# A change to a kernel

A Trainium2 kernel in raw Bass. Each change is traced through the code before it is run; then its result is given, and at the end why.

## The inputs

From the reference program:

~~~python
kernel_name = 'mk_conv_seq_d4_conv_nchw256_r2_3ae6a3'
~~~

The reference program's inputs, by name, type and shape:

~~~text
x: float32 [4, 128, 96, 96]
L0_conv_mag_w: float32 [128, 128]
L0_conv_mag_b: float32 [128]
L0_conv_phase_w: float32 [256, 256]
L0_conv_phase_b: float32 [256]
L0_conv_mag_gamma: float32 [128]
L0_conv_mag_beta: float32 [128]
L0_conv_mag_mean: float32 [128]
L0_conv_mag_var: float32 [128]
L0_conv_phase_gamma: float32 [256]
L0_conv_phase_beta: float32 [256]
L0_conv_phase_mean: float32 [256]
L0_conv_phase_var: float32 [256]
L0_conv_alpha: float32 [1]
L1_conv_cv1_w: float32 [64, 128]
L1_conv_cv1_b: float32 [64]
L1_conv_scale_w: float32 [1, 64, 1, 1]
L1_conv_in_proj_w: float32 [128, 64]
L1_conv_conv_w: float32 [64, 1, 3, 3]
L1_conv_conv_b: float32 [64]
L1_conv_x_proj_w: float32 [4, 10, 64]
L1_conv_dt_w: float32 [4, 64, 8]
L1_conv_dt_b: float32 [4, 64]
L1_conv_A_logs: float32 [256, 1]
L1_conv_Ds: float32 [256]
L1_conv_ln_g: float32 [64]
L1_conv_ln_b: float32 [64]
L1_conv_out_proj_w: float32 [64, 64]
L1_conv_cv2_w: float32 [128, 64]
L1_conv_cv2_b: float32 [128]
L2_conv_cpe1_w: float32 [128, 1, 3, 3]
L2_conv_cpe1_b: float32 [128]
L2_conv_n1_g: float32 [128]
L2_conv_n1_b: float32 [128]
L2_conv_inproj_w: float32 [128, 128]
L2_conv_inproj_b: float32 [128]
L2_conv_actproj_w: float32 [128, 128]
L2_conv_actproj_b: float32 [128]
L2_conv_dwc_w: float32 [128, 1, 3, 3]
L2_conv_dwc_b: float32 [128]
L2_conv_qk_w: float32 [128, 256]
L2_conv_qk_b: float32 [256]
L2_conv_lepe_w: float32 [128, 1, 3, 3]
L2_conv_lepe_b: float32 [128]
L2_conv_outproj_w: float32 [128, 128]
L2_conv_outproj_b: float32 [128]
L2_conv_cpe2_w: float32 [128, 1, 3, 3]
L2_conv_cpe2_b: float32 [128]
L2_conv_n2_g: float32 [128]
L2_conv_n2_b: float32 [128]
L2_conv_fc1_w: float32 [128, 512]
L2_conv_fc1_b: float32 [512]
L2_conv_fc2_w: float32 [512, 128]
L2_conv_fc2_b: float32 [128]
L3_conv_weight: float32 [128, 128, 3, 3]
~~~

## The kernel

This version passes the check below. Parts that the changes do not touch are left out, as marked.

~~~python
from contextlib import ExitStack
import numpy as np
import concourse.bass as bass
from concourse import mybir
F32 = mybir.dt.float32
BF16 = mybir.dt.bfloat16
ACT = mybir.ActivationFunctionType
ALU = mybir.AluOpType
ds = bass.ds
P = 128
CM = 64
ROWS = 8
HALF = ROWS // 2
BANK = 512
CREDIT = 3
QUERY = 6
AHEAD = 6
HEADS = 8
RANK = 8
EPS = 1e-5
TAPS = [(0, 0), (0, -1), (0, 1), (-1, 0), (1, 0), (-1, -1), (-1, 1), (1, -1), (1, 1)]
# ... lines 22 to 32 stand in the diff
    deepest = max(lag for lag, _ in stages)
    def step(t, parity, whole):
        for lag, stage in stages:
            if whole or 0 <= t - lag < count:
                stage(t - lag, (parity - lag) % 2)
    start = min(deepest + 1, count)
    pairs = 0 if unrolled else (count - 1 - start) // 2
    for t in range(start):
        step(t, t % 2, False)
    if pairs >= 2:
        with eng.Fori(0, pairs, 1) as k:
            for u in range(2):
                step(2 * k + (start + u), (start + u) % 2, True)
        start += 2 * pairs
    for t in range(start, count + deepest):
        step(t, t % 2, False)
def chained(eng, count, stages):
    deepest = max(lag for lag, _ in stages)
    def step(t):
        for lag, stage in stages:
            if 0 <= t - lag < 2 * count:
                stage((t - lag) // count, (t - lag) % count, (t - lag) % 2)
    for t in range(deepest + 2):
        step(t)
    for sweep, (start, stop) in enumerate(((deepest + 2, count), (count + deepest + 2, 2 * count))):
        pairs = (stop - start) // 2
        if pairs >= 2:
            with eng.Fori(0, pairs, 1) as k:
                for u in range(2):
                    for lag, stage in stages:
                        stage(sweep, 2 * k + (start + u - lag - sweep * count), (start + u - lag) % 2)
            start += 2 * pairs
        for t in range(start, stop + deepest + (2 if sweep == 0 else 0)):
            step(t)
def overlapped(eng, count, runs, static=()):
    def blocks(t):
        return [[t - start - lag for lag, _ in stages] for start, stages in runs]
    def active(t):
        found = []
        for n, bs in enumerate(blocks(t)):
            if any(0 <= b < count for b in bs):
                if n in static or not all(1 <= b <= count - 2 for b in bs):
                    return None
                found.append(n)
        return found
    stop = max(start + max(lag for lag, _ in stages) for start, stages in runs) + count
    t = 0
    while t < stop:
        inside, pairs = active(t), 0
        while inside and t + 2 * pairs + 1 < stop and active(t + 2 * pairs) == inside == active(t + 2 * pairs + 1):
            pairs += 1
        if pairs >= 2:
            with eng.Fori(0, pairs, 1) as k:
                for u in range(2):
                    for n in inside:
                        start, stages = runs[n]
                        for lag, stage in stages:
                            stage(2 * k + (t + u - start - lag), (t + u - start - lag) % 2)
            t += 2 * pairs
            continue
        for bs, (start, stages) in zip(blocks(t), runs):
            for b, (lag, stage) in zip(bs, stages):
                if 0 <= b < count:
                    stage(b, b % 2)
        t += 1
def build(nc, t, out):
    B, _, S, _ = t["x"].shape
    NB = S // ROWS
    N = S * S
    BLK = ROWS * S
    HC = HALF * S
# ... lines 104 to 117 left out
    with ctx:
# ... lines 119 to 145 left out
        def mat(name, cols=P, rows=P, dt=F32):
            names[name] = sb("m_" + name, [rows, cols], dt)
            return names[name]
        ident = mat("ident")
        cen128 = mat("cen128")
        avg128 = mat("avg128")
        avg64 = mat("avg64")
# ... lines 153 to 157 left out
        same_half = mat("same_half")
# ... lines 159 to 162 left out
        cen64 = mat("cen64", CM)
# ... lines 164 to 178 left out
        groups = {"fc1_b": 4, "taps": 36, "l1taps": 6, "l1_D": 4, "fc1_o": 4, "q_bs": 4, "q_b1": 2, "q_nb": 2}
        at, width = {}, 0
        for name in HOST_COLS + CHIP_COLS:
            at[name] = width
            width += groups[name] if name in groups else 1
        host_width = at[CHIP_COLS[0]]
        cols = sb("cols", [P, width])
        def col(name, n=0, rows=slice(0, P)):
            return cols[rows, at[name] + n:at[name] + n + 1]
# ... lines 188 to 199 left out
        def signal(name, owner):
            s = sem(name)
            block_signals.append((s, owner))
# ... lines 203 to 220 left out
        for d in "fr":
            c_sets.append({k: signal(f"c{d}_{k}", o) for k, o in (
# ... lines 223 to 269 left out
        f2_z = signal("f2_z", "a")
        f2_num = signal("f2_num", "p")
        f2_phiz = signal("f2_phiz", "v")
        f2_centre = signal("f2_centre", "a")
        f2_conv = signal("f2_conv", "p")
        f2_lepe = signal("f2_lepe", "v")
        f2_ta = signal("f2_ta", "g")
        f2_out = signal("f2_out", "p")
        f2_t2 = signal("f2_t2", "v")
        f2_tab = [sem(f"f2_tab{n}") for n in range(2)]
        v_stored = sem("v_stored")
        x_stored = [sem(f"x_stored{n}") for n in range(2)]
        x_shifted = [sem(f"x_shifted{n}") for n in range(2)]
        ti_stored = [sem(f"ti_stored{n}") for n in range(2)]
        ti_shifted = [sem(f"ti_shifted{n}") for n in range(2)]
        shift_begun = sem("shift_begun")
        rows_seen = sem("rows_seen")
        side_taps = sem("side_taps")
        v_shifted = [sem(f"v_shifted{n}") for n in range(2)]
        g_fc1 = signal("g_fc1", "p")
        g_gelu = signal("g_gelu", "a")
        g_fc2 = signal("g_fc2", "p")
        g_x3 = signal("g_x3", "v")
        g_tap7 = signal("g_tap7", "v")
        g_t = signal("g_t", "v")
        g_yc = signal("g_yc", "p")
        g_sq = signal("g_sq", "a")
        g_var = signal("g_var", "p")
        g_log = signal("g_log", "a")
        g_rstd = signal("g_rstd", "a")
        g_tn = signal("g_tn", "v")
        g_sign = signal("g_sign", "a")
        h_mm = signal("h_mm", "p")
        h_scale = signal("h_scale", "a")
        h_store = [sem(f"h_store{n}") for n in range(2)]
        borders = sem("borders")
        tap_done = [sem(f"tap_done{n}") for n in range(CHAIN)]
        l0_steps = sem("l0_steps")
        l0_join = sem("l0_join")
        setup_steps = sem("setup_steps")
        def credit(eng, owner):
            for s, o in block_signals:
                if o == owner:
                    eng.sem_inc(s, CREDIT * (4 if s is g_fc1 or s is g_gelu else 1))
            for n, s in enumerate(tap_done):
                if owner == ("a" if n == 0 else "v"):
                    eng.sem_inc(s, CREDIT)
        def all_done(eng, i, *signals):
            eng.wait_ge(ready, 1)
            for s in signals:
                k = 4 if s is g_fc1 or s is g_gelu else 1
                eng.wait_ge(s, i * (NB * k) + (NB + CREDIT) * k)
        G_ALL = (g_fc1, g_gelu, g_fc2, g_x3, g_sign)
        rhs_l1 = R[0][0:CM, 0:2 * CM]
        cv1 = R[0][0:CM, 256:384]
        opj2 = R[0][0:CM, 384:512]
        cv2T = R[0][0:CM, 512:640]
        cv2Ts = R[0][0:CM, 640:768]
        xp_r = R[1][0:RANK, 0:4 * P]
        dt_r = R[1][0:RANK, 512:512 + 4 * P]
        bc_r = R[1][0:2, 1024:1024 + 4 * P]
        half_ones = R[1][0:2, 1536:1664]
        ones_row = R[1][0:1, 1664:1792]
        kb_row = R[1][0:1, 1792:1920]
        w3_nat = R[2][:, 0:9 * P]
        w3_T = R[2][:, 9 * P:18 * P]
        reptaps = {c: R[3][:, 12 * n:12 * n + 12] for n, c in enumerate(shifted)}
        shift_mask = R[3][:, 64:96]
        raw_in = R[3][:, 128:256]
# ... lines 339 to 345 stand in the diff
            (rhs_l1, t["inprojT"]),
            (cv1, t["cv1_w"]), (opj2[:, 0:64], t["out_proj"]), (opj2[:, 64:128], t["out_proj"]), (cv2T, t["cv2T"]),
            (raw_in, t["inproj_w"]), (raw_act, t["actproj_w"]), (raw_fc1, t["fc1_w"]),
            (fc2[:, :].rearrange("p (j o) -> p j o", j=4), t["fc2_w"].rearrange("(j p) o -> p j o", p=P)),
            (w_q[:, :], t["qk_w"][:, 0:P]), (w_k[:, :], t["qk_w"][:, P:2 * P]),
            (w_out[:, :], t["outproj_w"]), (kb_row, t["kb_row"]), (half_ones, t["c_half"]),
            (w3_nat, t["w3_nat"]), (w3_T, t["w3_T"]),
            (cols[:, 0:host_width], t["cols"]),
        ]
        for j in range(2):
# ... lines 356 to 361 stand in the diff
                loads.append((reptaps[conv][32 * q:32 * q + 32, :].rearrange("c (j w) -> c j w", j=4),
                              t["cols"].rearrange("(j c) n -> c j n", j=4)[:, :, c0:c0 + 3]))
        below = slice(at["l1taps"] + 3, at["l1taps"] + 6)
        late_loads = [(cols[CM:P, below], t["cols"][0:CM, below])]
        for k in range(4):
            lo, hi = P * k + CM * (k % 2), P * k + CM * (k % 2) + CM
            late_loads.append((xp_r[:, lo:hi], t["x_proj"][k, 0:RANK, :]))
            late_loads.append((dt_r[:, lo:hi], t["dt_wT"][k]))
        for sweep in range(2):
            for half in range(2):
                for what in range(2):
                    c0 = P * (2 * sweep + what) + CM * half
                    late_loads.append((bc_r[half:half + 1, c0:c0 + CM],
                                       t["x_proj"][2 * sweep + half, RANK + what:RANK + what + 1, :]))
        def by_row(ap):
            return ap.rearrange("p (r w) -> p r w", w=S)
        def is_first(b):
            return isinstance(b, int) and b == 0
        def following(b):
            return b if isinstance(b, int) and b == NB - 1 else b + 1
        def kcs(p):
            return R[3][:, (2 + 2 * p) * BLK:(4 + 2 * p) * BLK].rearrange("p (n c) -> p n c", n=NT)
        def tok_table(p, which):
            v = region_tile(3, 6 + p).rearrange("p (s n j) -> p s n j", s=2, n=NT)[:, which]
            return v.unsqueeze(3).broadcast_to((P, NT, CM, 2))
        def by_pairs(ap):
            return ap.rearrange("p n (j e) -> p n j e", e=2)
        def by_tile(ap):
            return ap.rearrange("p (n c) -> p n c", n=NT)
        def signs():
            return R[0][:, :].bitcast(BF16)[:, SP * SP:2 * SP * SP].rearrange("p (h w) -> p h w", w=SP)
        def pad_rows(k, b, parts, up=0):
            return padded(k)[parts, ds(ROWS * b + (1 - up), ROWS), 1:1 + S].rearrange("p (a r) w -> p a r w", a=2)
        def token_psum(p):
            v = psum[:, 5 - 3 * p:8 - 3 * p, :].rearrange("p a c -> p (a c)")[:, 0:NT * 2 * P]
            return v.rearrange("p (n c) -> p n c", c=2 * P)
        def shifted_rows(p):
            return work[:, 6 * BLK + p * REP:6 * BLK + (p + 1) * REP]
        def quarter(n):
            return R[2][:, n * QUARTER:(n + 1) * QUARTER]
        x_tile = [region_tile(2, p) for p in range(2)]
        pair_sum = [R[2][:, (8 + 2 * p) * QUARTER:(10 + 2 * p) * QUARTER] for p in range(2)]
        quad_sum = [quarter(12 + p) for p in range(2)]
        low_pos = [quarter(14 + p) for p in range(2)]
        low_wide = [R[2][:, (16 + 2 * p) * QUARTER:(18 + 2 * p) * QUARTER] for p in range(2)]
        high = [R[2][:, 5 * BLK + p * 9 * S:5 * BLK + (p + 1) * 9 * S].rearrange("p (r w) -> p r w", w=S)
                for p in range(2)]
        hs_pos = [R[2][:, (30 + 4 * p) * QUARTER:(34 + 4 * p) * QUARTER] for p in range(2)]
        hs_neg = [R[2][:, (38 + 4 * p) * QUARTER:(42 + 4 * p) * QUARTER] for p in range(2)]
        low_neg = [quarter(46 + p) for p in range(2)]
        out_low = R[2][:, 48 * QUARTER:50 * QUARTER]
        def scanned(eng, i, sweep, key, b, back):
            if sweep == 1 and isinstance(b, int) and b < back:
                eng.wait_ge(c_sets[0][key], done(i, NB - back + b))
            else:
                eng.wait_ge(c_sets[sweep][key], done(i, b - back))
        def sweep_block(sweep, b):
            return b if sweep == 0 else b * (-1) + (NB - 1)
        block = ctx.enter_context(nc.Block())
        @block.sync
        def _(sp):
            for dst, src in loads:
                sp.dma_start(dst, src).then_inc(setup_loaded, 16)
            sp.wait_ge(setup_vec, 1)
            sp.wait_ge(setup_loaded, 16 * len(loads))
            for dst, src in late_loads:
                sp.dma_start(dst, src).then_inc(late_loaded, 16)
            for p in range(2):
                sp.sem_inc(h_store[p], 16)
# ... lines 431 to 580 left out
        def _(a):
            credit(a, "a")
            a.wait_ge(setup_loaded, 16 * len(loads))
            a.wait_ge(setup_vec, 2)
            a.activation(col("root"), col("mag_var"), ACT.Sqrt, bias=col("eps"))
            a.activation(col("root2"), col("ph_var"), ACT.Sqrt, bias=col("eps"))
            a.activation(w3[:, :], w3_T, ACT.Sign)
            a.activation(w3_nat, w3_nat, ACT.Abs, accum_out=col("w3_s"))
            a.activation(col("l1_A0"), col("l1_A0"), ACT.Exp)
            a.activation(col("l1_A1"), col("l1_A1"), ACT.Exp).then_inc(setup_act, 1)
# ... lines 591 to 602 left out
            def silu_z(i):
                def stage(b, p):
# ... lines 605 to 607 left out
                    for half, up in ((slice(0, CM), 0), (slice(CM, P), 1)):
                        a.activation(pad_rows(3, b, half, up=up), rows_of(pair(3))[0:CM], ACT.Identity,
# ... lines 610 to 615 left out
            def scale_out(i, bank):
                def stage(b, p):
                    a.wait_ge(h_mm, done(i, b))
                    a.wait_ge(h_store[p], landed(i, b, p))
                    a.activation(halves(tile(p)), pair(bank(p)), ACT.Copy, scale=col("w3_s")).then_inc(h_scale, 1)
                return stage
            def conv_run(i):
                def silu_u(b, p):
                    a.wait_ge(b_mm, done(i, b))
                    a.activation(halves(flat(2, b)[0:CM]), pair(2 * p)[0:CM], ACT.Silu, bias=col("l1_cb", rows=slice(0, CM)))
                    turned = R[2][CM:P, 0:N].rearrange("p (w h) -> p h w", h=S)[:, ds(ROWS * b, ROWS), :]
                    a.activation(turned.rearrange("p (a r) w -> p a r w", a=2), rows_of(pair(2 * p))[CM:P], ACT.Silu,
                                 bias=col("l1_cb", rows=slice(CM, P))).then_inc(b_act, 1)
                return [(3, silu_u)]
            def middle(i, following_runs):
                def soft(sweep, b, p):
# ... lines 632 to 640 left out
                    a.activation(tile(p), tile(p), ACT.Ln, bias=col("one")).then_inc(c["log"], 1)
# ... lines 642 to 659 left out
                def root(b, p):
                    a.wait_ge(d_var, done(i, b))
                    a.activation(tile(p)[:, 0:HC], psum[:, 4, 0:HC], ACT.Ln, bias=col("eps")).then_inc(d_log, 1)
# ... lines 663 to 666 left out
                norm_run = [(0, turned), (2, root), (1, squares)]
# ... lines 668 to 678 left out
                def root(b, p):
                    a.wait_ge(e1["var"], done(i, b))
                    a.activation(halves(tile(2 + p)), pair(6), ACT.Ln, bias=col("eps")).then_inc(e1["log"], 1)
# ... lines 682 to 690 left out
                cpe1_run = [(0, cpe1_centre), (3, root), (2, squares)]
                def silu_act(b, p):
                    a.wait_ge(e2_mm, done(i, b))
                    a.activation(halves(flat(2, b)), pair(0), ACT.Silu, bias=col("act_o")).then_inc(e2_act, 1)
# ... lines 695 to 721 left out
                def query_exp(b, p):
                    a.wait_ge(f2_q, done(i, b))
                    a.wait_ge(f2_phi, done(i, b - 2))
                    for j in range(2):
                        last = a.activation(region_tile(3, 8 + p)[:, HC * j:HC * (j + 1)], psum[:, QUERY + j, 0:HC], ACT.Relu,
                                            scale=-1.0, bias=col("q_nb", j))
# ... lines 728 to 733 left out
                def reciprocal(b, p):
                    a.wait_ge(f2_den, done(i, b))
                    a.activation(pair(2), pair(2), ACT.Ln, bias=col("tiny")).then_inc(f2_log, 1)
# ... lines 737 to 750 left out
                def g_root(b, p):
                    a.preload_act_table_set("natural_log_exp_and_others")
                    a.wait_ge(g_var, done(i, b))
                    a.activation(halves(tile(2 + p)), pair(6), ACT.Ln, bias=col("eps")).then_inc(g_log, 1)
# ... lines 755 to 776 left out
        def _(pe):
            credit(pe, "p")
            pe.wait_ge(setup_vec, 3)
            pe.wait_ge(setup_loaded, 16 * len(loads))
# ... lines 781 to 789 left out
            pe.matmul(psum[:, 3, 0:1], rhs_l1, col("l1_cv1b", rows=slice(0, CM)), start=True, stop=True)
# ... lines 791 to 796 left out
            def product(bank, terms):
                for s in range(2):
                    for n, (weights, moving) in enumerate(terms):
# ... lines 800 to 808 left out
            def shifted_taps(conv, bank, p, fresh):
                rows = shifted_rows(p).rearrange("p (j r w) -> p j r w", j=4, w=SP)
                for dw in range(3):
                    for j in range(4):
                        for s in range(2):
                            c0, half = P * dw + 32 * j, slice(CM * s, CM * s + CM)
                            last = pe.matmul(psum[32 * j:32 * j + 32, bank + s, 0:HC], shifted[conv][half, c0:c0 + 32],
                                             rows[half, j, :, dw:dw + S], start=(fresh and dw == 0), stop=(dw == 2))
# ... lines 817 to 832 left out
            def l3(i, bank, lag):
                def stage(b, p):
# ... lines 835 to 839 left out
                    for s in range(2):
                        for n, (dh, dw) in enumerate(TAPS):
# ... lines 842 to 847 left out
            def conv_run(i):
                def l1_conv(b, p):
# ... lines 850 to 853 left out
                    for n in range(3):
                        for s in range(2):
                            half = slice(CM * s, CM * s + CM)
                            rows = padded(3)[half, ds(ROWS * b + (2 + (HALF - 1) * s), HALF), n:n + S]
                            pe.matmul(psum[:, 2 * p + s, 0:HC], lower[n][half, :], rows, start=(n == 0), stop=False)
                    pe.wait_ge(b_taps[2], done(i, b))
                    for s in range(2):
                        last = pe.matmul(psum[:, 2 * p + s, 0:HC], same_half[:, :], static(tile(6 + p))(s), start=False,
# ... lines 862 to 864 left out
            def middle(i, following_runs):
# ... lines 866 to 879 left out
                def yc(b, p):
# ... lines 881 to 883 left out
                    for s in range(2):
                        last = pe.matmul(psum[CM * s:CM * s + CM, 2 * p, 0:HC], cen64[:, :], static(tile(4 + p))(s),
                                         start=True, stop=True)
                    last.then_inc(d_yc, 1)
                def var(b, p):
                    pe.wait_ge(d_sq, done(i, b))
                    pe.wait_ge(d_log, done(i, b - 1))
                    pe.matmul(psum[:, 4, 0:HC], avg64[:, :], tile(p)[:, 0:HC], start=True, stop=True).then_inc(d_var, 1)
                def l1_out(b, p):
# ... lines 893 to 895 left out
                    for s in range(2):
                        half = slice(CM * s, CM * s + CM)
                        last = pe.matmul(psum[:, 6 + s, 0:HC], w_l1out[half, :], flat(1, b)[half, 0:HC], start=True, stop=True)
# ... lines 899 to 907 left out
                def centre(b, p):
                    pe.wait_ge(e1["t"], done(i, b))
                    pe.wait_ge(e1["tn"], done(i, b - 2))
                    product(2 + 2 * p, [(cen128, image_rows(1, b))]).then_inc(e1["yc"], 1)
                def var(b, p):
# ... lines 913 to 918 left out
                    product(6, [(avg128, static(tile(2 + p)))]).then_inc(e1["var"], 1)
# ... lines 920 to 938 left out
                def keys(b, p):
# ... lines 940 to 946 left out
                    for n in range(NT):
                        tokens = region_tile(3, p)[:, P * n:P * (n + 1)]
                        pe.matmul(kin[:, n, 0:P], tokens, w_k[:, :], start=True, stop=True)
                        last = pe.transpose(kin[:, n, P:2 * P], tokens, ident[:, :])
# ... lines 951 to 958 left out
                def kv_sum(b, p):
# ... lines 960 to 977 left out
                    for n in range(NT):
# ... lines 979 to 981 left out
                        last = pe.matmul(psum[32 * j:32 * j + 32, 1, 0:P], avg128[:, 0:32],
# ... lines 983 to 989 left out
                pe.matmul(psum[:, 5, 0:P], acc[:, 0:P], ident[:, :], start=True, stop=True)
                pe.matmul(psum[:, 5, P:2 * P], acc[:, P:2 * P], ident[:, :], start=True, stop=True)
                pe.matmul(psum[:, 4, 300:301], acc[:, 2 * P:3 * P], col("part"), start=True, stop=True)\
                    .then_inc(kv_pe, 1)
                pe.wait_ge(kv_vec, i * 4 + 2)
                pe.matmul(psum[:, 0, 0:P], ident[:, :], turned[:, 0:P], start=True, stop=False)
# ... lines 996 to 1008 left out
                def attend(b, p):
                    pe.wait_ge(f2_qc, done(i, b))
                    pe.wait_ge(f2_qs, done(i, b))
                    pe.wait_ge(f2_lepe, done(i, b - 1))
                    pe.sem_inc(shift_begun, 1)
                    for which, weights in enumerate((kv, kv_rot)):
                        for j in range(2):
                            for s in range(2):
                                half = slice(CM * s, CM * s + CM)
                                last = pe.matmul(psum[CM * j:CM * j + CM, 4 + s, 0:HC], weights[half, CM * j:CM * j + CM],
                                                 static(region_tile(3, 4 + 2 * which + p)[half])(j), start=(which == 0),
                                                 stop=False)
                    last.then_inc(f2_num, 1)
                def convolve(b, p):
                    pe.wait_ge(v_shifted[p], i * (32 * NB) + (b * 32 + (64 - 32 * p)))
                    pe.sem_inc(shift_begun, 1)
                    shifted_taps("lepe", 4, p, False).then_inc(f2_conv, 1)
                def project(b, p):
                    pe.wait_ge(f2_ta, done(i, b))
                    pe.wait_ge(f2_t2, done(i, b - 1))
                    product(0, [(w_out, static(tile(2 + p)))]).then_inc(f2_out, 1)
                pipelined(pe, NB, [(2, attend), (2, convolve), (3, project), (0, next_query), (0, denominator)], unrolled=True)
                def g_centre(b, p):
                    pe.wait_ge(g_t, done(i, b))
                    pe.wait_ge(g_tn, done(i, b - 1))
                    product(2, [(cen128, flat_rows(3, b))]).then_inc(g_yc, 1)
                def g_variance(b, p):
                    pe.wait_ge(g_sq, done(i, b))
                    pe.wait_ge(g_log, done(i, b - 1))
                    product(6, [(avg128, static(tile(2 + p)))]).then_inc(g_var, 1)
                def up(j):
                    def stage(b, p):
                        if j == 0:
                            if is_first(b):
                                pe.wait_ge(f2_t2, done(i, NB - 1))
                            pe.wait_ge(g_tn, done(i, b))
                        pe.wait_ge(g_gelu, steps(i, b, 4, 4 * CREDIT + j))
                        product(0, [(fc1[:, P * j:P * (j + 1)], flat_rows(2, b))]).then_inc(g_fc1, 1)
                    return stage
                def down(j):
                    def stage(b, p):
                        if j == 0:
                            pe.wait_ge(g_x3, done(i, b - 1))
                        pe.wait_ge(g_gelu, steps(i, b, 4, 4 * CREDIT + j + 1))
                        for s in range(2):
                            last = pe.matmul(psum[:, 4 + s, 0:HC], fc2[:, P * j:P * (j + 1)], static(tile(4 + j))(s),
                                             start=(j == 0), stop=(j == 3))
                        if j == 3:
                            last.then_inc(g_fc2, 1)
                    return stage
                mlp = [(3, up(0)), (4, down(3)), (3, up(1)), (2, g_centre), (3, up(2)), (2, g_variance),
                       (3, down(0)), (3, up(3)), (3, down(1)), (3, down(2))]
                overlapped(pe, NB, [(0, mlp)] + following_runs, static=(2,))
            overlapped(pe, NB, [(0, [(3, xz(0)), (0, l0(0))]), (NB, conv_run(0))], static=(1,))
            with pe.Fori(0, B - 1, 1) as i:
                middle(i, [(15, [(3, xz(i + 1)), (0, l0(i + 1)), (0, l3(i, lambda p: 5, 1))]), (15 + NB, conv_run(i + 1))])
            middle(B - 1, [])
            pipelined(pe, NB, [(0, l3(B - 1, lambda p: 5 * p, 2))])
        @block.vector
        def _(v):
            credit(v, "v")
            count = [0]
            def link(ins):
                count[0] += 1
                ins.then_inc(setup_steps, 1)
                v.wait_ge(setup_steps, count[0])
            v.memset(xp_r, 0.0)
            v.memset(dt_r, 0.0)
            link(v.memset(bc_r, 0.0))
            v.memset(ones_row, 1.0).then_inc(setup_vec, 1)
            v.wait_ge(setup_loaded, 16 * len(loads))
# ... lines 1080 to 1085 stand in the diff
            link(v.tensor_scalar(cv2Ts, cv2T, col("l1_scale", rows=slice(0, CM)), None, ALU.mult))
            v.memset(col("spare"), 0.0).then_inc(setup_vec, 1)
            v.wait_ge(setup_act, 1)
            for name, root_name in (("mag", "root"), ("ph", "root2")):
                link(v.reciprocal(col(root_name), col(root_name)))
                link(v.tensor_tensor(col(name + "_s"), col(name + "_gamma"), col(root_name), ALU.mult))
                link(v.tensor_tensor(col(name + "_o"), col(name + "_b"), col(name + "_mean"), ALU.subtract))
                link(v.tensor_tensor(col(name + "_o"), col(name + "_o"), col(name + "_s"), ALU.mult))
                link(v.tensor_tensor(col(name + "_o"), col(name + "_o"), col(name + "_beta"), ALU.add))
                link(v.tensor_scalar(col(name + "_ns"), col(name + "_s"), -1.0, None, ALU.mult))
                link(v.tensor_scalar(col(name + "_no"), col(name + "_o"), -1.0, None, ALU.mult))
            v.tensor_scalar(col("nalpha"), col("alpha"), -1.0, None, ALU.mult)
            for n in range(2):
                v.tensor_scalar(col(f"l1_A{n}"), col(f"l1_A{n}"), -1.0, None, ALU.mult)
            v.tensor_scalar(col("w3_s"), col("w3_s"), 1.0 / (9 * P), None, ALU.mult)
            for j in range(2):
                v.tensor_scalar(col("q_b1", j), col("q_bs", 2 * j), 1.0, None, ALU.add)
                v.tensor_scalar(col("q_nb", j), col("q_bs", 2 * j), -1.0, None, ALU.mult)
                v.memset(kmean[j][:, :], 0.0)
            for conv in ("cpe1", "cpe2"):
                v.tensor_scalar(tap_weight(conv, (0, 0)), tap_weight(conv, (0, 0)), 1.0, None, ALU.add)
            link(v.reduce_sum(col("Dsum"), cols[:, at["l1_D"]:at["l1_D"] + 4], mybir.AxisListType.X))
            link(v.tensor_tensor(shift_mask[:, :], ident[:, 0:32], ident[:, 32:64], ALU.add))
            link(v.tensor_tensor(shift_mask[:, :], shift_mask[:, :], ident[:, 64:96], ALU.add))
            link(v.tensor_tensor(shift_mask[:, :], shift_mask[:, :], ident[:, 96:128], ALU.add))
            for conv in shifted:
                for dw in range(3):
                    for j in range(4):
                        c0 = P * dw + 32 * j
                        v.tensor_scalar(shifted[conv][:, c0:c0 + 32], shift_mask[:, :], reptaps[conv][:, 3 * j + dw:3 * j + dw + 1],
                                        None, ALU.mult)
            v.tensor_scalar(w_in[:, :], raw_in, col("n1_g"), None, ALU.mult)
            v.tensor_scalar(w_act[:, :], raw_act, col("n1_g"), None, ALU.mult)
            v.tensor_scalar(fc1[:, :], raw_fc1, col("n2_g"), None, ALU.mult)
            v.wait_ge(setup_pe, 1)
            v.wait_ge(late_loaded, 16 * len(late_loads))
            for n in range(3):
                v.tensor_scalar(lower[n][:, :], same_half[:, :], col("l1taps", 3 + n), None, ALU.mult)
            v.tensor_copy(w_xz[:, :], psum[:, 0, 0:128])
            v.tensor_copy(w_l1out[:, :], psum[:, 0, 256:384])
            v.tensor_copy(kbias[:, :], psum[:, 0, 384:512])
            for n in range(2):
                v.tensor_copy(w_dt[n][:, :], psum[:, 1, P * n:P * (n + 1)])
                v.tensor_copy(w_B[n][:, :], psum[:, 2, 2 * P * n:2 * P * n + P])
                v.tensor_copy(w_C[n][:, :], psum[:, 2, 2 * P * n + P:2 * P * (n + 1)])
            v.tensor_copy(col("xz_b"), psum[:, 3, 0:1])
            v.tensor_tensor(col("in_o"), psum[:, 3, 2:3], col("in_b"), ALU.add)
            v.tensor_tensor(col("act_o"), psum[:, 3, 3:4], col("act_b"), ALU.add)
            v.tensor_tensor(cols[:, at["fc1_o"]:at["fc1_o"] + 4], psum[:, 3, 4:8], cols[:, at["fc1_b"]:at["fc1_b"] + 4], ALU.add)
            link(v.memset(R[0][:, :], 0.0))
            v.sem_inc(ready, 1)
            def begin(i, over):
                def split(b, p):
                    xr = x_tile[p].rearrange("p (r w) -> p r w", w=S)
                    pairs = pair_sum[p].rearrange("p (r w) -> p r w", w=S // 2)
                    quads = quad_sum[p].rearrange("p (r w) -> p r w", w=S // 2)
                    wide = low_wide[p].rearrange("p (r w e) -> p r w e", w=S // 2, e=2)
                    wrows = low_wide[p].rearrange("p (r w) -> p r w", w=S)
                    v.wait_ge(x_in[p], landed(i, b, p))
                    v.tensor_tensor(pairs, xr[:, :, 0::2], xr[:, :, 1::2], ALU.add).then_inc(l0_steps, 1)
                    v.wait_ge(l0_steps, steps(i, b, 3, 1))
                    v.tensor_tensor(quads, pairs[:, 0::2, :], pairs[:, 1::2, :], ALU.add).then_inc(l0_steps, 1)
                    v.wait_ge(l0_steps, steps(i, b, 3, 2))
                    v.wait_ge(l0_mm, done(i, b - 2))
                    v.tensor_scalar(wide, quads.unsqueeze(3).broadcast_to((P, HALF, S // 2, 2)), 0.25, None, ALU.mult)\
                        .then_inc(l0_steps, 1)
                    v.wait_ge(l0_steps, steps(i, b, 3, 3))
                    v.tensor_tensor(high[p][:, 1:1 + ROWS, :].rearrange("p (r e) w -> p r e w", e=2),
                                    xr.rearrange("p (r e) w -> p r e w", e=2),
# ... lines 1155 to 1193 left out
            def middle(i, following_runs):
# ... lines 1195 to 1204 left out
                def scan(sweep, b, p):
# ... lines 1206 to 1209 left out
                    start = col("zero") if is_first(b) else tile(7 - p)[:, edge:edge + 1]
# ... lines 1211 to 1220 left out
                def rows(b, p):
# ... lines 1222 to 1224 left out
                    v.scalar_tensor_tensor(out=tile(4 + p)[0:CM], in0=flat(2, b)[0:CM], scalar=col("Dsum", rows=slice(0, CM)),
                                           in1=flat(3, b)[0:CM], op0=ALU.mult, op1=ALU.add).then_inc(d_rows, 1)
                def normalise(b, p):
                    v.wait_ge(d_rstd, done(i, b))
                    v.wait_ge(d_gate, done(i, b - 2))
                    v.scalar_tensor_tensor(out=tile(2 + p)[:, 0:HC], in0=tile(p)[:, 0:HC], scalar=col("l1_g"),
                                           in1=psum[:, 2 * p, 0:HC], op0=ALU.mult, op1=ALU.mult).then_inc(d_norm, 1)
                def gate(b, p):
                    v.wait_ge(d_norm, done(i, b))
                    v.scalar_tensor_tensor(out=flat(1, b)[:, 0:HC], in0=tile(2 + p)[:, 0:HC], scalar=col("l1_b"),
                                           in1=flat(1, b)[:, 0:HC], op0=ALU.add, op1=ALU.mult).then_inc(d_gate, 1)
                def residual(b, p):
                    v.wait_ge(d_mm, done(i, b))
                    x = prow(0, b).rearrange("p (a r) w -> p a r w", a=2)
                    v.scalar_tensor_tensor(out=x, in0=rows_of(pair(6)), scalar=col("cv2_b"), in1=x, op0=ALU.add, op1=ALU.add)\
# ... lines 1240 to 1263 left out
                def ti(b, p):
                    v.wait_ge(e2_in, done(i, b))
                    v.tensor_scalar(prow(3, b).rearrange("p (a r) w -> p a r w", a=2), rows_of(pair(6)), col("in_o"),
# ... lines 1267 to 1286 left out
                def key_turned(b, p):
# ... lines 1288 to 1290 left out
                    for which, given in enumerate((f1_kc, f1_ks)):
# ... lines 1292 to 1295 left out
                def query_phi(b, p):
                    v.wait_ge(f2_exp, done(i, b))
                    v.wait_ge(f2_qs, done(i, b - 2))
                    for j in range(2):
                        half = slice(HC * j, HC * (j + 1))
                        last = v.scalar_tensor_tensor(out=tile(p)[:, half], in0=psum[:, QUERY + j, 0:HC], scalar=col("q_b1", j),
                                                      in1=region_tile(3, 8 + p)[:, half], op0=ALU.add, op1=ALU.max)
# ... lines 1303 to 1316 left out
                for j in range(2):
                    own = slice(CM * j, CM * j + CM)
                    for s in range(2):
                        half = slice(CM * s, CM * s + CM)
                        last = v.tensor_scalar(kmean[j][half, half], headmask[own, own], psum[own, 4, 300:301], float(P) / N,
# ... lines 1322 to 1326 left out
                    for s in range(2):
                        last = v.scalar_tensor_tensor(out=kv[CM * s:CM * s + CM, own], in0=psum[own, 0, own], scalar=1.0 / N,
                                                      in1=headmask[own, own], op0=ALU.mult, op1=ALU.mult)
                last.then_inc(kv_vec, 1)
                v.wait_ge(kv_pe, i * 3 + 3)
                v.tensor_copy(kv_rot[:, :], psum[:, 1, 0:P]).then_inc(kv_vec, 1)
                def bank_tap(n):
                    def stage(b, p):
                        if n == 1:
                            v.wait_ge(f2_conv, done(i, b))
                        else:
                            v.wait_ge(side_taps, sided(i, "lepe", b, 1))
                        v.scalar_tensor_tensor(out=rows_of(pair(4)),
                                               in0=prow(0, b, *TAPS[n]).rearrange("p (a r) w -> p a r w", a=2),
                                               scalar=tap_weight("lepe", TAPS[n]), in1=rows_of(pair(4)),
                                               op0=ALU.mult, op1=ALU.add).then_inc(side_taps, 1)
                    return stage
                def add_taps(b, p):
                    v.wait_ge(side_taps, sided(i, "lepe", b, 2))
                    v.wait_ge(f2_centre, done(i, b))
                    v.wait_ge(f2_out, done(i, b - 2))
                    v.tensor_tensor(halves(tile(2 + p)), halves(tile(4 + p)), pair(4), ALU.add).then_inc(f2_lepe, 1)
                def weigh(b, p):
                    v.wait_ge(f2_z, done(i, b))
                    v.tensor_tensor(halves(tile(p)), halves(tile(p)), pair(2), ALU.mult).then_inc(f2_phiz, 1)
                def residual2(b, p):
                    v.wait_ge(f2_out, done(i, b))
                    for s in range(2):
                        x = prow(1, b, rows=HALF, skip=HALF * s)
                        last = v.scalar_tensor_tensor(out=x, in0=pair(0)[:, s].rearrange("p (r w) -> p r w", w=S),
                                                      scalar=col("out_b"), in1=x, op0=ALU.add, op1=ALU.add)
                    last.then_inc(f2_t2, 1)
                pipelined(v, NB, [(0, next_query_phi), (0, weigh), (1, bank_tap(1)), (1, bank_tap(2)), (1, add_taps),
                                  (2, residual2)])
                def tap_7(b, p):
                    acc = by_row(chain_tile(p))
                    v.wait_ge(tap_done[-1], tapped(i, b))
                    v.scalar_tensor_tensor(out=acc, in0=prow(1, b, *TAPS[7]), scalar=tap_weight("cpe2", TAPS[7]), in1=acc,
                                           op0=ALU.mult, op1=ALU.add).then_inc(g_tap7, 1)
                def tap_8(b, p):
                    v.wait_ge(g_tap7, done(i, b))
                    v.scalar_tensor_tensor(out=by_row(flat(3, b)), in0=prow(1, b, *TAPS[8]),
                                           scalar=tap_weight("cpe2", TAPS[8]), in1=by_row(chain_tile(p)),
                                           op0=ALU.mult, op1=ALU.add).then_inc(g_t, 1)
                def g_normalise(b, p):
                    v.wait_ge(g_rstd, done(i, b))
                    v.tensor_tensor(halves(flat(2, b)), halves(tile(2 + p)), pair(2), ALU.mult).then_inc(g_tn, 1)
                def x3(b, p):
                    v.wait_ge(g_fc2, done(i, b))
                    v.scalar_tensor_tensor(out=halves(flat(3, b)), in0=pair(4), scalar=col("fc2_b"),
                                           in1=halves(flat(3, b)), op0=ALU.add, op1=ALU.add).then_inc(g_x3, 1)
                taps = [(1, chain_tap(v, i, "cpe2", tap, 1, chain_tile)) for tap in VECTOR_TAPS]
                mlp = [(4, x3)] + taps + [(2, g_normalise), (1, tap_7), (1, tap_8)]
                overlapped(v, NB, [(0, mlp)] + following_runs)
            overlapped(v, NB, [(0, begin(0, False)), (NB, conv_run(0))])
            with v.Fori(0, B - 1, 1) as i:
                middle(i, [(15, begin(i + 1, True)), (15 + NB, conv_run(i + 1))])
            middle(B - 1, [])
def constants(S):
    f = np.float32
    c, d = np.arange(P)[:, None], np.arange(P)[None, :]
    eye = (c == d).astype(f)
    same_half = (c % CM == d % CM).astype(f)
    cen64 = same_half - f(1 / CM)
    rot = np.zeros((P, P), f)
    rot[0::2, 1::2][np.arange(P // 2), np.arange(P // 2)] = -1
    rot[1::2, 0::2][np.arange(P // 2), np.arange(P // 2)] = 1
    half = np.zeros((2, P), f)
# ... lines 1395 to 1401 stand in the diff
    ang = np.concatenate([np.broadcast_to(at[:, None, :], (S, S, k)), np.broadcast_to(at[None, :, :], (S, S, k))], -1)
    nb, blk = S // ROWS, ROWS * S
    ang = ang.reshape(nb, blk, 2 * k)
    cs = np.stack([np.cos(ang), np.sin(ang)]).astype(f)
    tok = cs.reshape(2, nb, blk // P, P, 2 * k).transpose(1, 3, 0, 2, 4).reshape(nb, P, blk)
    ch = np.repeat(cs, 2, axis=3).transpose(1, 3, 0, 2).reshape(nb, P, 2 * blk)
    out["tab_tok"], out["tab_ch"] = np.ascontiguousarray(tok), np.ascontiguousarray(ch)
    return out
def layout(x):
    g = {k: np.asarray(v) for k, v in x.items()}
    l0 = {k[8:]: v for k, v in g.items() if k.startswith("L0_conv_")}
    l1 = {k[8:]: v for k, v in g.items() if k.startswith("L1_conv_")}
    l2 = {k[8:]: v for k, v in g.items() if k.startswith("L2_conv_")}
    w3 = g["L3_conv_weight"]
    a = constants(g["x"].shape[-1])
    a["x"] = g["x"]
    a["ph_aT"], a["ph_bT"] = l0["phase_w"][:P, :P].T, l0["phase_w"][:P, P:].T
    a["magT"] = l0["mag_w"].T
    a["inprojT"], a["cv1_w"], a["out_proj"] = l1["in_proj_w"].T, l1["cv1_w"], l1["out_proj_w"]
    a["cv2T"], a["x_proj"], a["dt_wT"] = l1["cv2_w"].T, l1["x_proj_w"], l1["dt_w"].transpose(0, 2, 1)
    for name in ("inproj_w", "actproj_w", "fc1_w", "fc2_w", "qk_w", "outproj_w"):
        a[name] = l2[name]
    a["kb_row"] = l2["qk_b"][None, P:]
    a["w3_nat"] = w3.reshape(P, 9 * P)
    a["w3_T"] = w3.transpose(1, 2, 3, 0).reshape(P, 9 * P)
    def twice(v):
        return np.concatenate([v, v])
    A, Ds, cw = l1["A_logs"].reshape(4, CM), l1["Ds"].reshape(4, CM), l1["conv_w"].reshape(CM, 9)
    columns = {
        "mag_b": l0["mag_b"], "mag_gamma": l0["mag_gamma"], "mag_beta": l0["mag_beta"], "mag_mean": l0["mag_mean"],
# ... lines 1432 to 1438 stand in the diff
        "out_b": l2["outproj_b"], "cpe2_b": l2["cpe2_b"], "n2_g": l2["n2_g"], "n2_b": l2["n2_b"], "fc2_b": l2["fc2_b"],
        "fc1_b": l2["fc1_b"].reshape(4, P).T,
        "taps": np.concatenate([l2[c + "_w"].reshape(P, 9) for c in ("cpe1", "dwc", "lepe", "cpe2")], axis=1),
        "l1taps": np.concatenate([np.concatenate([cw[:, 0:3], cw[:, 3:6]]),
                                  np.concatenate([cw[:, 6:9], np.zeros((CM, 3), cw.dtype)])], axis=1),
        "l1_D": twice(Ds.T),
    }
    a["cols"] = np.concatenate([columns[n].reshape(P, -1) for n in HOST_COLS], axis=1)
    return {k: np.ascontiguousarray(v) for k, v in a.items()}
def kernel(**inputs):
    import concourse.bacc as bacc
    from concourse.bass_utils import run_bass_kernel_spmd
    arrays = layout(inputs)
    nc = bacc.Bacc("TRN2", target_bir_lowering=False, num_devices=1)
    aps = {k: nc.dram_tensor("in_" + k, v.shape, mybir.dt.from_np(v.dtype), kind="ExternalInput").ap()
           for k, v in arrays.items()}
    out = nc.dram_tensor("out", arrays["x"].shape, F32, kind="ExternalOutput").ap()
    build(nc, aps, out)
    got = run_bass_kernel_spmd(nc, [{"in_" + k: v for k, v in arrays.items()}], core_ids=[0])
    return got.results[0]["out"]
~~~

## The check

Each version is built for the chip and then run in the instruction-level simulator with its race detector on. The run must end, and the outputs must be finite and agree with the reference within bounds. A version can fail by a data race, a semaphore race, a deadlock, NaN or inf, wrong values, a read of memory that it has not written, or a refusal by the build. The simulator fills memory that was never written with NaN and refuses most reads of bytes that still belong to an earlier tile. The race detector takes semaphore waits and drains, with what follows from them, as order. Queue order serves between TensorE's matmuls and transposes, except in the row-tile case below; on another engine it does not order a compute instruction's write after an earlier compute instruction's read, whatever the distance. It also counts as data races, when nothing orders them, two engines on one PSUM bank and 32-partition quadrant, reads included; two matmuls from different row tiles of one tiling mode into one bank and quadrant; and two Pool instructions in which different Q7 cores both read or both write the same 16 partitions, the cores being counted from each operand's start partition. A wait on an engine's compute instruction covers its earlier compute instructions. Most reads of SBUF or PSUM bytes last written under another tensor's name are refused, padding included.

## Change 1, to the kernel above

~~~diff
--- before.py
+++ after.py
@@ -22,11 +22,11 @@
 VECTOR_TAPS = (1, 2, 3, 4, 5, 6)
 CHAIN = 1 + len(VECTOR_TAPS)
 HOST_COLS = ["mag_b", "mag_gamma", "mag_beta", "mag_mean", "mag_var", "ph_b", "ph_gamma", "ph_beta", "ph_mean", "ph_var",
-             "alpha", "l1_dtb0", "l1_dtb1", "l1_A0", "l1_A1", "l1_g", "l1_b", "l1_scale", "l1_cb", "l1_cv1b", "cv2_b",
+             "alpha", "l1_dtb0", "l1_dtb1", "l1_A0", "l1_A1", "l1_gb", "l1_scale", "l1_cb", "l1_cv1b", "cv2_b",
              "cpe1_b", "n1_g", "n1_b", "in_b", "act_b", "dwc_b", "q_b", "lepe_b", "out_b", "cpe2_b", "n2_g", "n2_b",
              "fc2_b", "fc1_b", "taps", "l1taps", "l1_D"]
 CHIP_COLS = ["fc1_o", "mag_s", "mag_o", "mag_ns", "mag_no", "ph_s", "ph_o", "ph_ns", "ph_no", "nalpha", "xz_b",
-             "in_o", "act_o", "q_bs", "q_b1", "q_nb", "w3_s", "spare", "zero", "one", "part", "eps", "tiny", "Dsum", "root", "root2"]
+             "in_o", "act_o", "q_bs", "q_b1", "q_nb", "w3_s", "spare", "l1_g", "zero", "l1_b", "one", "part", "eps", "tiny", "Dsum", "root", "root2"]
 def tap_column(tap):
     return 3 * (tap[0] + 1) + tap[1] + 1
 def pipelined(eng, count, stages, unrolled=False):
@@ -339,7 +339,7 @@
         raw_act = R[3][:, 256:384]
         raw_fc1 = R[3][:, 384:896]
         loads = [
-            (ident[:, :], t["c_ident"]), (cen128[:, :], t["c_cen128"]), (avg128[:, :], t["c_avg128"]), (avg64[:, :], t["c_avg64"]),
+            (ident[:, :], t["c_ident"]), (cen128[:, :], t["c_cen128"]), (avg128[:, :], t["c_avg128"]),
             (headmask[:, :], t["c_headmask"]), (rot[:, :], t["c_rot"]), (rotT[:, :], t["c_rotT"]),
             (cen64[:, :], t["c_cen64"][:, 0:CM]), (same_half[:, :], t["c_e2"]),
             (ph_a[:, :], t["ph_aT"]), (ph_b[:, :], t["ph_bT"]), (magT[:, :], t["magT"]),
@@ -356,6 +356,10 @@
             for s in range(2):
                 loads.append((cols[CM * s:CM * s + CM, at["q_bs"] + 2 * j:at["q_bs"] + 2 * j + 2],
                               t["cols"][CM * j:CM * j + CM, at["q_b"]:at["q_b"] + 2]))
+        for s in range(2):
+            for n, name in enumerate(("l1_g", "l1_b")):
+                loads.append((cols[CM * s:CM * s + CM, at[name]:at[name] + 2],
+                              t["cols"][CM * n:CM * n + CM, at["l1_gb"]:at["l1_gb"] + 2]))
         for conv in shifted:
             for q in range(4):
                 c0 = at["taps"] + 9 * convs.index(conv) + 6 * (q % 2)
@@ -1080,6 +1084,9 @@
             v.memset(col("zero"), 0.0)
             v.memset(col("one"), 1.0)
             v.memset(col("part"), 1.0 / 32)
+            for s in range(2):
+                for n in range(2):
+                    v.memset(avg64[CM * s:CM * s + CM, CM * n:CM * n + CM], 1.0 / CM if n == s else 0.0)
             v.memset(col("tiny"), 1e-6)
             link(v.memset(col("eps"), EPS))
             v.memset(col("spare"), 0.0).then_inc(setup_vec, 1)
@@ -1395,7 +1402,7 @@
     half[0, :CM], half[1, CM:] = 1, 1
     out = {"c_ident": eye, "c_cen128": eye - f(1 / P), "c_avg128": np.full((P, P), 1 / P, f),
            "c_headmask": (c // (P // HEADS) == d // (P // HEADS)).astype(f), "c_rot": rot, "c_rotT": rot.T.copy(),
-           "c_cen64": cen64, "c_avg64": (c // CM == d // CM).astype(f) * f(1 / CM), "c_e2": same_half, "c_half": half}
+           "c_cen64": cen64, "c_e2": same_half, "c_half": half}
     k = P // 4
     theta = f(1) / (f(10000.0) ** (np.arange(k, dtype=f) / f(k))).astype(f)
     at = (np.arange(S, dtype=f)[:, None] * theta).astype(f)
@@ -1432,7 +1439,7 @@
         "mag_var": l0["mag_var"], "ph_b": l0["phase_b"][:P], "ph_gamma": l0["phase_gamma"][:P],
         "ph_beta": l0["phase_beta"][:P], "ph_mean": l0["phase_mean"][:P], "ph_var": l0["phase_var"][:P],
         "alpha": np.repeat(l0["alpha"], P), "l1_dtb0": l1["dt_b"][:2].ravel(), "l1_dtb1": l1["dt_b"][2:].ravel(),
-        "l1_A0": A[:2].ravel(), "l1_A1": A[2:].ravel(), "l1_g": twice(l1["ln_g"]), "l1_b": twice(l1["ln_b"]),
+        "l1_A0": A[:2].ravel(), "l1_A1": A[2:].ravel(), "l1_gb": np.concatenate([l1["ln_g"], l1["ln_b"]]),
         "l1_scale": twice(l1["scale_w"].ravel()), "l1_cb": twice(l1["conv_b"]), "l1_cv1b": twice(l1["cv1_b"]),
         "cv2_b": l1["cv2_b"], "cpe1_b": l2["cpe1_b"], "n1_g": l2["n1_g"], "n1_b": l2["n1_b"], "in_b": l2["inproj_b"],
         "act_b": l2["actproj_b"], "dwc_b": l2["dwc_b"], "q_b": l2["qk_b"][:P], "lepe_b": l2["lepe_b"],
~~~

### Trace

1. The diff, in order.
 - HOST_COLS: `l1_g`, `l1_b` give way to one column `l1_gb`. CHIP_COLS: `l1_g` goes before `zero` and `l1_b` between `zero` and `one`. Buffer `cols`, dictionary `at`, `host_width`.
 - `loads`: the DMA into `avg64` goes.
 - `loads`: four DMAs of shape [64, 2] go into `cols` at `l1_g` and `l1_b`, from `t["cols"]` at `l1_gb`. Semaphore `setup_loaded`.
 - Vector setup: four memsets of 64x64 blocks of `avg64`.
 - `constants`: `c_avg64` goes.
 - `layout`: `l1_gb` is ln_g followed by ln_b.

2. Column numbers. Host: ten mag and ph columns (0 to 9), alpha to l1_A1 at 10 to 14, `l1_gb` 15, `l1_scale` 16, `l1_cb` 17, `l1_cv1b` 18, `cv2_b` 19, `cpe1_b` to `n2_b` 20 to 31, `fc2_b` 32, `fc1_b` 33 to 36, `taps` 37 to 72, `l1taps` 73 to 78, `l1_D` 79 to 82. So `host_width` is 83. Chip: `fc1_o` 83 to 86, mag 87 to 90, ph 91 to 94, `nalpha` 95, `xz_b` 96, `in_o` 97, `act_o` 98, `q_bs` 99 to 102, `q_b1` 103 and 104, `q_nb` 105 and 106, `w3_s` 107, `spare` 108, `l1_g` 109, `zero` 110, `l1_b` 111, `one` 112, `part` 113, `eps` 114, `tiny` 115, `Dsum` 116, `root` and `root2` 117 and 118. The width is 119, against 118 before. That is 476 bytes against 472, and both round up to 480 at a 32-byte grain; the growth is 4 bytes at most.

3. Does the host array agree with `at`? `a["cols"]` concatenates `columns[n].reshape(P, -1) for n in HOST_COLS`. `l1_gb` is 64 + 64 = 128 values, since `twice(l1["ln_g"])` had to fill 128 rows before. It gives one column, so the array is 83 wide, which is what `cols[:, 0:host_width]` takes. The key `l1_gb` exists in `columns`, and no name in HOST_COLS is left without a key. The tap and l1taps reads go through `at` and shift with it.

4. The new loads by hand. s=0, n=0: rows 0 to 63, columns 109 and 110, from DRAM rows 0 to 63, columns 15 and 16. Column 109 gets ln_g and column 110 (`zero`) gets l1_scale. s=0, n=1: rows 0 to 63, columns 111 and 112, from DRAM rows 64 to 127: column 111 gets ln_b, column 112 (`one`) gets l1_scale. s=1 repeats both on rows 64 to 127. So all 128 rows of `l1_g` hold ln_g twice and `l1_b` ln_b twice, matching the old `twice` values. Row offset CM*n chooses g or b and CM*s the destination, which is the right way round.

5. Do any of the loads overlap each other? The four new ones cover 109-110 and 111-112 on disjoint halves. The host load covers 0 to 82, the `q_bs` loads 99 to 102. The late load covers l1taps 76 to 78. No byte is named by two early loads, so the unordered DMAs do not meet.

6. The spill into `zero` and `one` is the doubtful place: does l1_scale survive there, or race with the memsets? The vector block has `v.wait_ge(setup_loaded, 16 * len(loads))`, and the next lines are `v.memset(col("zero"), 0.0)` and `v.memset(col("one"), 1.0)`. The wait takes the full total, which includes the new entries because `len(loads)` is computed when the engine bodies are traced, after the appends. The Trainium skill's DMA page says that only the full count means that all data has landed; here every load's 16 is demanded, so no mixture of partial counts can satisfy it. The memsets therefore come after the DMA writes and restore 0 and 1 in all rows.

7. Could a reader see `zero` or `one` before the memsets? Their printed readers are `start = col("zero")` in the scan and `bias=col("one")` in `soft`, both in the main loops behind the setup. ScalarE's setup reads `eps` after `setup_vec` 2. `eps`, `part` and `tiny` at 113 to 115 lie beyond the spill. Closed.

8. Readers of `l1_g` and `l1_b`: `normalise` and `gate` on VectorE, after its own wait on `setup_loaded`. No memset touches 109 or 111. The operands are still [128, 1] fp32 scalars at element-aligned addresses.

9. `avg64` memsets. s=0, n=0: rows 0 to 63, columns 0 to 63, 1/64. s=0, n=1: rows 0 to 63, columns 64 to 127, 0.0. s=1, n=0: rows 64 to 127, columns 0 to 63, 0.0. s=1, n=1: 1/64. This is `(c // CM == d // CM) / CM` exactly, and 1/64 is exact in fp32. All 128x128 elements are written, the blocks are disjoint, and start partitions 0 and 64 are ordinary for VectorE. The tile is its own `mat("avg64")`, with no DMA left into it.

10. Does TensorE read `avg64` in `var` only after those writes? The signals are: `ones_row` memset gives `setup_vec` 1, the first `spare` memset gives 2, and the second `spare` memset after `cv2Ts` gives 3. PE begins with `pe.wait_ge(setup_vec, 3)`. The four memsets come before `link(v.memset(col("eps"), EPS))`, whose `setup_steps` wait covers them, and therefore before both later increments. The removed DMA took no wait with it except its share of the total, which shrank on both sides. The count of `setup_steps` does not change, since the new memsets have no `link`.

11. Is the sum for `setup_loaded` consistent? The list loses 1 entry and gains 4. SP, ACT, PE and VectorE all wait for `16 * len(loads)`, and each entry adds 16. SP issues late loads after the same wait. No literal total is printed anywhere.

12. Leftover names: `t["c_avg64"]` was read only in the removed load among the printed lines; `constants` and `layout` no longer make it. `at["l1_g"]` and `at["l1_b"]` resolve through CHIP_COLS.

13. Weighing. The riskiest new access is the two-column DMA that overruns into `zero` and `one`; it is closed by the full `setup_loaded` wait directly before the memsets of those columns. The next is the `avg64` fill, closed by `pe.wait_ge(setup_vec, 3)`. Values match the old ones on every row. The forecast is that the version passes.

Verdict before the run: it passes the check (chance of passing: 95 in 100).

### Result

The version passed the check. It also gave the right result on a Trainium2 chip.

## Why change 1 passed

A near version failed with a data race:

~~~text
RaceCondition: Single-core race (core 0)
WRITE(m_avg64) without proper synchronization with prior op WRITE(m_avg64) which is DVE instruction #8, but this WRITE is only synchronized with DVE instructions through #3.
Prior Instruction I-11901 : DVE Memset out=[dt.float32@m_avg64_set:[[128, 128], [1, 128]]] mode=Const constant=0 
Current Instruction I-11902 : DVE Memset out=[dt.float32@m_avg64_set:[[128, 64], [1, 64]]] mode=Const constant=1015021568 
~~~

From that version to this one:

~~~diff
--- before.py
+++ after.py
@@ -1085,7 +1085,7 @@
             v.memset(col("one"), 1.0)
             v.memset(col("part"), 1.0 / 32)
-            v.memset(avg64[:, :], 0.0)
             for s in range(2):
-                v.memset(avg64[CM * s:CM * s + CM, CM * s:CM * s + CM], 1.0 / CM)
+                for n in range(2):
+                    v.memset(avg64[CM * s:CM * s + CM, CM * n:CM * n + CM], 1.0 / CM if n == s else 0.0)
             v.memset(col("tiny"), 1e-6)
             link(v.memset(col("eps"), EPS))
~~~

The easiest place to break is the fill of `avg64`. Four memsets sit on VectorE with no wait between them: `for n in range(2): v.memset(avg64[CM * s:CM * s + CM, CM * n:CM * n + CM], 1.0 / CM if n == s else 0.0)`. Each writes its own 64x64 block, so no element is written twice and the four need no order. `link(v.memset(col("eps"), EPS))` then waits for a later VectorE instruction, which covers them, and `pe.wait_ge(setup_vec, 3)` holds TensorE's read back.

The near version zeroed all of `avg64` and then wrote 1/64 over a diagonal block. Its message names that pair: the `[[128, 128], [1, 128]]` constant-0 memset, DVE #8, and the `[[128, 64], [1, 64]]` memset with constant 1015021568, the bits of 1/64. "Only synchronized with DVE instructions through #3" fits the wait in `link(v.memset(bc_r, 0.0))`, the third VectorE memset. The deciding rule comes from the message: VectorE queue order does not order two writes of the same bytes.

The second place is the two-column DMAs, which also drop `l1_scale` into `zero` and `one`. `v.wait_ge(setup_loaded, 16 * len(loads))` stands before the memsets that restore those columns. By the Trainium skill's DMA page, only the full count means the data has landed.

The trace in hindsight. The forecast was right. Step 9 decided it with "the blocks are disjoint", and step 10 closed the read by TensorE; step 6 closed the spill. Recounted: `host_width` 83, `l1_g` 109, `zero` 110, `l1_b` 111, `one` 112, width 119 against 118, and `loads` loses 1 entry and gains 4. Step 9 used disjointness mainly to match the values and did not say that overlapping memsets without a wait would race, which the near version's run shows. The result settles that the spilled columns and the new fill give correct values, in the simulator and, by its own run, on the chip. Whether the near version computes wrongly on a chip is not run.

To carry over. When a constant loaded by DMA is instead built by several VectorE memsets, check that their regions are disjoint or that a wait separates any overlap. When a load is widened past its column, check that the full-count wait precedes the writes that restore the neighbour.
